# A change to a kernel

A Trainium2 kernel in raw Bass. Each change is traced through the code before it is run; then its result is given, and at the end why.

## The kernel

This version passes the check below. Parts that the changes do not touch are left out, as marked.

~~~python
from contextlib import ExitStack
import concourse.bass as bass
from concourse import mybir
F32 = mybir.dt.float32
I32 = mybir.dt.int32
U32 = mybir.dt.uint32
ALU = mybir.AluOpType
ACT = mybir.ActivationFunctionType
AX_X = mybir.AxisListType.X
P = 128
class Order:
    def __init__(self, eng, sem, visit, per, before=0):
        self.eng, self.sem, self.base, self.per, self.k = eng, sem, before + visit * per, per, 0
# ... lines 14 to 38 left out
    def take(self, *shape, parts=P):
        n = 1
        for s in shape:
            n *= s
        ap = self.tensor[0:parts, self.at:self.at + n]
        self.at += n
        assert self.at <= self.words, ("SBUF is full", self.at, self.words)
        if len(shape) == 2:
            ap = ap.rearrange("p (a b) -> p a b", a=shape[0])
        elif len(shape) == 3:
            ap = ap.rearrange("p (a b c) -> p a b c", a=shape[0], b=shape[1])
        return ap
def repeat(eng, first, last, body):
    body(first)
    with eng.Fori(first + 1, last) as turn:
        body(turn)
# ... lines 55 to 64 left out
B, C, HW = 16, 128, 1024
IMG = 32
NBLK = B * HW // P
KB = HW // P
PAIRS = B // 2
# ... lines 70 to 72 left out
HALO = HW + 2 * IMG
GROUPS = 2
GB = NBLK // GROUPS
# ... lines 76 to 78 left out
TILES0 = -(-(2 * GB + E8 - 1) // RING) * RING
# ... lines 80 to 82 left out
CT = CAP // P
assert CT * P == CAP
DVE_SHARE = 3
EARLY = 5
# ... lines 87 to 94 stand in the diff
CG = 8
NCG = C // CG
EDGE = KER // 2
DX = 2 * IMG - 1
# ... lines 99 to 101 left out
def metaformer(nc, x, se_w1, se_b1, se_w2, se_b2, down_w, gus, moe_wg, moe_w1, moe_w2, moe_w3, moe_b3,
               codebook, conv_bias, gate_w, ffn_w1, ffn_b1, ffn_w2, ffn_b2, out):
    hid = se_w1.shape[0]
    with ExitStack() as ctx:
        sems = {}
        def sem(name):
            if name not in sems:
                sems[name] = ctx.enter_context(nc.semaphore(name))
            return sems[name]
        WORDS = 53200
        arena = Arena(ctx.enter_context(nc.sbuf_tensor("arena", [P, WORDS], F32)), WORDS)
        tp = [ctx.enter_context(nc.psum_tensor(f"tp{i}", [P, 1024], F32)) for i in range(2)]
        zp = [ctx.enter_context(nc.psum_tensor(f"zp{i}", [P, 512], F32)) for i in range(2)]
        gp = [ctx.enter_context(nc.psum_tensor(f"gp{i}", [P, 512], F32)) for i in range(2)]
        xt = arena.take(NBLK, P)
        idle = arena.take(2)
        ident = arena.take(P)
# ... lines 119 to 121 left out
        ln_mean = arena.take(NBLK)
        ln_rstd = arena.take(NBLK)
# ... lines 124 to 138 left out
        slot = arena.take(2, NBLK)
        weight = arena.take(2, NBLK)
        row_id = arena.take(2, NBLK)
        fill = arena.take(ROW_W)
        piece = arena.take(4, ROW_W)
        piece_slot = arena.take(4)
# ... lines 145 to 160 left out
        xs = [arena.take(2, KB, XS_W) for _ in range(2)]
# ... lines 162 to 165 left out
        g2r = [arena.take(2, 8, P) for _ in range(2)]
        zz = [arena.take(2, HW) for _ in range(2)]
        xr = [arena.take(HW) for _ in range(2)]
# ... lines 169 to 171 left out
        zst = arena.take(4, 6)
        zmv = arena.take(2, 2)
# ... lines 174 to 180 stand in the diff
        m3_s = arena.take(E8 * F0)
        tile_in = [arena.take(ROW_W) for _ in range(RING)]
        act_t = [arena.take(FC0, P) for _ in range(2)]
        assert arena.at <= phase + NBLK // 2 * P
        arena.at = phase + NBLK * P
        m2_s = arena.take(E8, FC0, P)
        b3_s = arena.take(E8 * F0)
        tok_t = [arena.take(P) for _ in range(2)]
        act_h = [arena.take(F0) for _ in range(2)]
        act_g = [arena.take(F0) for _ in range(2)]
        y_tile = [arena.take(P) for _ in range(RING)]
        mean_2, rstd_2 = arena.take(2 * KB), arena.take(2 * KB)
        mean_c, rstd_c = ([z[:, KB * u:KB * (u + 1)] for u in range(2)] for z in (mean_2, rstd_2))
        var_c = arena.take(2 * KB)
# ... lines 195 to 205 stand in the diff
        arena.at = phase
        piece_more = arena.take(4, ROW_W)
        more_slot = arena.take(4)
        tn4 = [arena.take(KB, P) for _ in range(2)]
        tnc4 = [arena.take(KB, P) for _ in range(2)]
        fw1 = [arena.take(F1) for _ in range(2)]
        fw2 = [arena.take(FC1, P) for _ in range(2)]
        fb1 = [arena.take(FC1) for _ in range(2)]
        fb2 = [arena.take(P) for _ in range(2)]
        quad_in = [arena.take(QT, ROW_W) for _ in range(CT // QT)]
# ... lines 216 to 222 stand in the diff
        var_r = arena.take(2 * KB)
        st_r = arena.take(2 * KB, 6)
        rsi_r = arena.take(2 * KB)
        rst_r = arena.take(2 * KB)
# ... lines 227 to 243 stand in the diff
        tap_sign = piece[0:KER * KER, 2, 0:P]
# ... lines 245 to 250 stand in the diff
        def pipeline(eng, visit, route=None, aside=None):
            visit(0, 0, True, False, False)
            if aside is not None:
                aside(0)
            visit(1, 1, True, True, False)
            if aside is not None:
                aside(1)
            with eng.Fori(1, 3) as turn:
                visit(2 * turn, 0, True, True, True)
                visit(2 * turn + 1, 1, True, True, True)
            if route is not None:
                route(0)
            visit(6, 0, True, True, True)
            visit(7, 1, True, True, True)
            visit(PAIRS, 0, False, True, True)
            visit(PAIRS + 1, 1, False, False, True)
            if route is not None:
                route(1)
        @block.sync
        def _(sp):
            ld = lambda dst, src: sp.dma_start(dst, src, allow_slow_non_contiguous=True).then_inc(sem("const_in"), 16)
# ... lines 272 to 277 left out
            ld(b2_se, se_b2.rearrange("(h a) -> h a", a=1))
            ld(moe_wg_s, moe_wg)
# ... lines 280 to 289 stand in the diff
                    sp.dma_start(codes[CODES:CODES + P].rearrange("(p a) -> p a", a=1), code_val[:, 0:1],
                                 allow_slow_non_contiguous=True).then_inc(sem("codes_out"), 16)
                    sp.wait_ge(sem("codes_out"), 32)
                    for row in range(KER * KER):
# ... lines 294 to 306 stand in the diff
                             ).then_inc(sem(f"fill_out{m}"), 16)
            def visit(i, s, front, mid, back):
                if front and not (isinstance(i, int) and i == PAIRS - 1):
# ... lines 310 to 317 left out
                if front:
                    for b in range(2):
                        for k in range(KB):
                            sp.wait_ge(sem("g2_ready"), 4 * (2 * i + b) + k // 2 + 1)
                            sp.dma_start(g2r[s][16 * k:16 * k + 16, b].rearrange("a j c -> a j c"), g2n[:, k, :]
                                         ).then_inc(sem("g2r_in"), 16)
                if isinstance(i, int) and i == PAIRS + 1:
                    sp.wait_ge(sem("z_ready"), 8 * PAIRS)
                    for dst, src in ((m1_s, moe_w1), (m3_s, moe_w3)):
                        sp.dma_start(dst.rearrange("p (e f) -> p e f", e=E8), src.rearrange("e d f -> d e f")
                                     ).then_inc(sem("moe_in"), 16)
                if back:
                    m = int(isinstance(i, int))
                    if not (isinstance(i, int) and i == PAIRS + 1):
                        fill_slots(m, (i - 2 - 4 * m) * (TILES0 // 4), TILES0 // 4)
            pipeline(sp, visit, aside=aside)
            sp.wait_ge(sem("lg_ready"), PAIRS)
# ... lines 335 to 345 stand in the diff
                    sp.wait_ge(sem(f"y_out{q}"), 16 * (g * turns + turn))
                    sp.dma_start(tile_in[q], slots[g][bass.ds((turn * RING + q) * P, P), :]
                                 ).then_inc(sem(f"tile_in{q}"), 16)
            rows = E8 * CT // (turns - 1)
            by_token = results.rearrange("(k p s) c -> p k (s c)", p=P, s=2)
# ... lines 351 to 369 stand in the diff
            load_toep(0)
            sp.wait_ge(sem("weighed"), 2)
            def beside(turn, u):
                if isinstance(turn, int):
                    for q in range(RING if turn == 0 else 0):
                        sp.wait_ge(sem(f"y_out{q}"), 16 * turns)
# ... lines 376 to 385 stand in the diff
            with sp.Fori(1, turns // 2) as turn:
                for u in range(2):
                    beside(2 * turn + u, u)
            load_tiles(1, turns - 1)
# ... lines 390 to 400 stand in the diff
                load_toep(g)
            sp.wait_ge(sem("x3_ready"), C // 4)
            def load_expert(e, s):
                for dst, src in ((fw1[s], ffn_w1[bass.ds(e, 1)].rearrange("e d f -> d (e f)")),
# ... lines 405 to 407 left out
                    sp.dma_start(dst, src, allow_slow_non_contiguous=True).then_inc(sem(f"expert_in{s}"), 16)
            load_expert(0, 0)
            load_expert(1, 1)
            for q in range(8):
                sp.wait_ge(sem(f"piece_out{q}"), 16 * sent(3, GB // 2, q))
            per = CT // QT
            def load_quads(pair, s):
                for m in range(per):
                    sp.wait_ge(sem(f"yq_out{m}"), 64 * (2 * pair + s))
                    sp.dma_start(quad_in[m], slots[2][bass.ds((2 * per * pair + per * s + m) * QT * P, QT * P), :]
# ... lines 418 to 420 left out
            with sp.Fori(1, E8 // 2) as pair:
                for s in range(2):
                    sp.wait_ge(sem("yq_ready"), per * (2 * pair - 1 + s))
                    load_expert(2 * pair + s, s)
# ... lines 425 to 436 stand in the diff
            n = [0]
# ... lines 438 to 441 left out
            g.memset(ident, 0.0)
            g.memset(idle, 0.0)
# ... lines 444 to 449 stand in the diff
            for k in range(2):
                g.iota(row_id[:, k, :].bitcast(I32), pattern=[[2 * P, NBLK]], base=k, channel_multiplier=2)
# ... lines 452 to 455 left out
            link(g.iota(tap_sign.bitcast(I32), pattern=[[1, P]], base=0, channel_multiplier=1))
# ... lines 457 to 461 left out
            g.memset(sig[:, :, 0:IMG], 0.0)
# ... lines 463 to 477 left out
            g.memset(t32[:, 4:5], 0.0).then_inc(sem("pool_const"), 1)
            pool.wait_ge(sem("code_idx"), 1)
            for a in range(CODES // P):
                g.indirect_dma_start(code_val[:, a:a + 1], None, codebook.rearrange("(n a) -> n a", a=1),
                                     bass.IndirectOffsetOnAxis(ap=code_idx[:, a:a + 1].bitcast(U32), axis=0),
                                     bounds_check=CODES - 1, oob_is_err=False).then_inc(sem("codes_in"), 16)
            def alone(name, count):
                pool.wait_ge(sem(name), count)
                if not isinstance(count, int):
                    pool.sem_inc(sem("passed"), 1)
            def send(r, q, turn):
                row, place = piece_of(q)
                g.indirect_dma_start(slots[min(r, 2)], bass.IndirectOffsetOnAxis(ap=place.bitcast(U32), axis=0),
# ... lines 491 to 519 stand in the diff
                                     y_tile[q], None, bounds_check=2 * TOKENS - 1, oob_is_err=False
                                     ).then_inc(sem(f"y_out{q}"), 16)
            def piece_out(r, turn, q):
                if q % 2 == 0:
                    alone(f"pieces_made{q // 2 % 2}", (r - 1) * (GB // 2) + turn + 1)
                send(r, q, turn)
# ... lines 526 to 528 left out
            g.memset(toep[0].rearrange("p a b c -> p (a b c)"), 0.0).then_inc(sem("toep_zero"), 1)
            with pool.Fori(0, 2 * GB // RING) as turn:
                for q in range(RING):
                    piece_out(1, RING // 4 * turn + q // 4, q % 4)
# ... lines 533 to 540 left out
            g.memset(toep[1].rearrange("p a b c -> p (a b c)"), 0.0).then_inc(sem("toep_zero"), 1)
# ... lines 542 to 566 left out
        def _(pe):
            t = nc.tensor
            pe.wait_ge(sem("pool_const"), 1)
# ... lines 570 to 572 left out
            t.matmul(gp[0][:, 2 * P:2 * P + E8], ones, moe_wg_s, start=True, stop=True).then_inc(sem("wt_done"), 1)
            pe.wait_ge(sem("w1t_ready"), 1)
            pe.wait_ge(sem("gus_in"), 16)
            for j in range(8):
                dst = tp[j % 2]
# ... lines 578 to 583 left out
            def visit(i, s, front, mid, back):
                c = 1 - s
                def product(j):
# ... lines 587 to 590 left out
                    dst = zp[j % 2][:, 0:2 * P].rearrange("p (b c) -> p b c", b=2)
# ... lines 592 to 595 left out
                    t.matmul(dst, w2t, g2r[c][:, :, j, :], start=False, stop=True).then_inc(sem("z_done"), 1)
# ... lines 597 to 609 left out
                if back:
                    for b in range(2):
# ... lines 612 to 614 left out
                        elif isinstance(i, int):
                            pe.wait_ge(sem("exp_ready"), 8 * PAIRS)
# ... lines 617 to 621 left out
                        if b == 0:
                            pe.wait_ge(sem("g2_ready"), 8 * (i if front else PAIRS))
# ... lines 624 to 645 left out
                if front:
                    pe.wait_ge(sem("xnc_ready"), 2 * i + 2)
                    if not (isinstance(i, int) and i == 0):
                        pe.wait_ge(sem("g2_ready"), 8 * i)
                    t.matmul(gp[0][0:hid, 0:2], w1t_se, xsum, start=True, stop=True).then_inc(sem("se1_done"), 1)
# ... lines 651 to 655 left out
                if front:
# ... lines 657 to 663 left out
                    for b in range(2):
# ... lines 665 to 676 left out
                        for kk in range(4):
                            pe.wait_ge(sem("ee_ready"), 4 * (2 * i + b) + min(4, kk + 2))
                            if b or kk >= 2:
                                pe.wait_ge(sem("g2_ready"), 4 * (2 * i + b) + kk - 1)
                            for k in (2 * kk, 2 * kk + 1):
                                dst = gp[kk % 2][:, 256 * (k % 2):256 * (k % 2) + P + 1]
# ... lines 683 to 687 left out
                                if k < KB - 1:
                                    m = t.matmul(dst[96:P], ee[0:IMG, k + 1, 0:IMG], xs[s][0:IMG, b, k + 1, 0:P + 1],
# ... lines 690 to 694 left out
            def ranks(r):
                pe.wait_ge(sem("picked"), r + 1)
                if r < 2:
                    pe.wait_ge(sem("g2_ready"), (48, 64)[r])
                    pe.wait_ge(sem("lg_ready"), (4, 8)[r])
                else:
                    pe.wait_ge(sem("ranks_read"), r)
# ... lines 702 to 708 stand in the diff
            pe.wait_ge(sem("ranks_read"), 2)
            experts_kept = [pe.alloc_register(f"expert_kept{n}") for n in range(3)]
            def expert_tiles(g):
                te = tile_expert[g].bitcast(I32)
                def up(turn, q, first=False):
# ... lines 714 to 717 left out
                    t.transpose(gp[0][:, 0:P], tile_in[q][:, 0:P], ident).then_inc(sem("tok_t_done"), 1)
# ... lines 719 to 770 left out
            def channels(turn):
                for n in range(8):
                    s, cc = (n // 2) % 2, 4 * (n % 2)
                    if n % 2 == 0:
                        pe.wait_ge(sem(f"toep_in{s}"), 64 * (2 * turn + n // 4 + 1))
                    if not isinstance(turn, int):
                        pe.wait_ge(sem("x3_ready"), 8 * turn)
                    for c in range(4):
# ... lines 779 to 790 stand in the diff
            pe.wait_ge(sem("x3_ready"), C // 4)
            def router(turn):
                for u in range(2):
# ... lines 794 to 796 left out
                    if not isinstance(turn, int):
                        pe.wait_ge(sem("tnc4_ready"), 2 * turn)
                    for k in range(KB):
                        m = t.transpose(tp[u][:, P * k:P * k + P], tn4[u][:, k, :], ident)
# ... lines 801 to 856 left out
            def output(turn):
                for u in range(2):
                    pe.wait_ge(sem("fin_ready"), 2 * turn + u + 1)
# ... lines 860 to 866 left out
        def _(act):
            A = nc.scalar.activation
            def visit(i, s, front, mid, back):
# ... lines 870 to 879 left out
                if front:
                    for b in range(2):
                        act.wait_ge(sem("f1_done"), 2 * i + b + 1)
                        if b == 0 and not (isinstance(i, int) and i < 2):
# ... lines 884 to 887 left out
                z_out(1)
# ... lines 889 to 894 stand in the diff
                    act.wait_ge(sem("lg_done"), i - 1)
                    A(logits[:, bass.ds(2 * KB * (i - 2), 2 * KB), :],
                      gp[1][:, 2 * P:2 * P + 2 * KB * E8].rearrange("p (k e) -> p k e", e=E8), ACT.Copy
# ... lines 898 to 901 left out
                if front:
                    for b in range(2):
                        act.wait_ge(sem("f2_done"), 2 * i + b + 1)
                        if not (isinstance(i, int) and i == 0):
                            act.wait_ge(sem("gram_done"), 8 * i)
                        A(sig[:, b, IMG:IMG + HW], tp[b][:, :], ACT.Copy, accum_out=xsum[:, b:b + 1]
# ... lines 908 to 914 left out
                if front:
                    act.wait_ge(sem("se2_done"), i + 1)
                    A(gatey, gp[0][:, 8:10], ACT.Sigmoid, bias=b2_se).then_inc(sem("gate_ready"), 1)
                    for b in range(2):
                        if b == 0:
                            act.wait_ge(sem("gate_ready"), i + 1)
                        A(sig[:, b, IMG:IMG + HW], sig[:, b, IMG:IMG + HW], ACT.Sigmoid, scale=gatey[:, b:b + 1]
                          ).then_inc(sem("sig_ready"), 1)
                    for b in range(2):
                        for kk in range(4):
# ... lines 925 to 927 left out
                            elif kk == 0 and not (isinstance(i, int) and i == 0):
                                act.wait_ge(sem("at_done"), 8 * i)
                            src = tp[kk // 2][:, 512 * (kk % 2):512 * (kk % 2) + 512].rearrange("p (a w) -> p a w", a=2)
                            A(ee[:, 2 * kk:2 * kk + 2, :], src[:, :, 0:WIN], ACT.Exp, scale=1.0 / C
                              ).then_inc(sem("exp_ready"), 1)
                        z_out(6 + b)
# ... lines 934 to 939 stand in the diff
                A(weight[:, 0, part], top[:, 2, :], ACT.Sigmoid)
                A(weight[:, 1, part], top[:, 2, :], ACT.Sigmoid, scale=-1.0).then_inc(sem("weighed"), 1)
            pipeline(act, visit, weights)
# ... lines 943 to 949 left out
            def tok_t_out(T, u):
                act.wait_ge(sem("tok_t_done"), T + 1)
                A(tok_t[u], gp[0][:, 0:P], ACT.Copy).then_inc(sem("tok_t_ready"), 1)
# ... lines 953 to 964 left out
            def normalise(n, u, k, blocks=KB // 2, before=0):
# ... lines 966 to 968 left out
                blk = blocks * n + k
# ... lines 970 to 986 left out
            def weigh_second(turn):
                for u in range(2):
                    act.wait_ge(sem(f"y_in{u}"), 16 * (KB // 2 + turn + 1))
# ... lines 990 to 1002 left out
            def router(turn):
                act.wait_ge(sem("stats4"), turn + 1)
                for u in range(2):
# ... lines 1006 to 1008 left out
                    for k in range(DVE_SHARE, KB):
                        blk = bass.ds(KB * n + k, 1)
# ... lines 1011 to 1024 left out
            def quad_t_out(Q, u):
                act.wait_ge(sem("quad_t_done"), Q + 1)
                A(quad_t[u], gp[0][:, :], ACT.Copy).then_inc(sem("quad_t_ready"), 1)
# ... lines 1028 to 1051 left out
            for u in range(2):
                act.wait_ge(sem(f"out_done{u}"), 16 * (NBLK // 8))
        @block.vector
        def _(dve):
# ... lines 1056 to 1060 left out
            dve.wait_ge(sem("pool_const"), 1)
# ... lines 1062 to 1073 left out
            v.tensor_copy(w1t, gp[0][:, 0:P]).then_inc(sem("w1t_ready"), 1)
# ... lines 1075 to 1079 left out
            def visit(i, s, front, mid, back):
# ... lines 1081 to 1127 left out
                if back:
                    o = Order(dve, sem("dve_back"), i - 2, 4 + STAT_LINKS + RSQRT_LINKS)
                    blk = 2 * KB * (i - 2)
                    blks = bass.ds(blk, 2 * KB)
# ... lines 1132 to 1141 left out
                    wide = lambda z: z.rearrange("p (k e) -> p k e", e=1).to_broadcast([P, 2 * KB, E8])
# ... lines 1143 to 1147 left out
                    v.tensor_tensor(lg, lg, wide(ln_rstd[:, blks]), ALU.mult).then_inc(sem("lg_ready"), 1)
                    o.end()
                if front:
# ... lines 1151 to 1156 left out
                    for b in range(2):
# ... lines 1158 to 1167 left out
                        if b or not (isinstance(i, int) and i == 0):
                            dve.wait_ge(sem("g2_ready"), 4 * (2 * i + b))
                        for kk in range(4):
                            dve.wait_ge(sem("at_done"), 4 * (2 * i + b) + kk + 1)
                            src = gp[kk % 2][:, :].rearrange("p (a w) -> p a w", a=2)
                            rd = rden[:, 2 * kk:2 * kk + 2]
                            o.link(v.tensor_tensor(rd, src[:, :, P], npad[:, 2 * kk:2 * kk + 2], ALU.add))
                            o.link(v.reciprocal(rd, rd))
                            v.tensor_tensor(g2n[:, 2 * kk:2 * kk + 2, :], src[:, :, 0:P],
                                            rd.rearrange("p (a c) -> p a c", c=1).to_broadcast([P, 2, P]), ALU.mult
                                            ).then_inc(sem("g2_ready"), 1)
                        o.end()
            def aside(n):
                if n == 1:
                    o = Order(dve, sem("dve_taps"), 0, 3)
                    ti = tap_sign.bitcast(I32)
                    o.link(v.tensor_scalar(ti, ti, 1, None, ALU.bitwise_and))
                    o.link(v.tensor_copy(tap_sign, ti))
                    o.link(v.tensor_scalar(tap_sign, tap_sign, 2.0, -1.0, ALU.mult, ALU.add))
# ... lines 1187 to 1192 stand in the diff
                half = slice(GB * (r % 2), GB * (r % 2) + GB)
                wide = lambda z: z.rearrange("p (k e) -> p k e", e=1).to_broadcast([P, GB, E8])
                per_e = lambda z: z.rearrange("p (k e) -> p k e", k=1).to_broadcast([P, GB, E8])
                best, second, gap, pick = (top[:, n, :] for n in range(4))
                work, place, both = (e_tmp[:, n] for n in range(3))
# ... lines 1198 to 1201 left out
                def first_of(value, src, hot):
                    o.link(v.tensor_reduce(value, src, AX_X, ALU.max))
                    o.link(v.tensor_tensor(work, src, wide(value), ALU.is_equal))
# ... lines 1205 to 1212 left out
                v.tensor_tensor(gap, best, second, ALU.subtract).then_inc(sem("gap"), 1)
                v.tensor_tensor(both, e_hot[:, 0], e_hot[:, 1], ALU.add).then_inc(sem("picked"), 1)
# ... lines 1215 to 1272 left out
            def make_pieces(r, turn, u, odd=0):
                blk = bass.ds(GB * (r % 2) + 2 * turn + u, 1)
                first = 2 * u + 4 * odd
                for q in (first, first + 1):
                    before = sent(r, turn - odd, q)
                    if not (isinstance(before, int) and before == 0):
                        dve.wait_ge(sem(f"piece_out{q}"), 16 * before)
                rows, place = (piece, piece_slot) if not odd else (piece_more, more_slot)
                both = slice(2 * u, 2 * u + 2)
# ... lines 1282 to 1338 left out
            def chunk_sum(n, u, turn, part):
                o, blocks = sums[u], KC
                mean, rstd = mean_c[u][:, 0:blocks], rstd_c[u][:, 0:blocks]
                if part == 0:
                    o = sums[u] = Order(dve, sem("dve_sum"), n, SUM_LINKS)
                    dve.wait_ge(sem(f"y_in{u}"), 16 * (turn + 1))
                    o.step(add_expert(n, u, 0, y_in))
                elif part == 1:
                    o.settle()
                    add_expert(n, u, 1, y_in).then_inc(sem("x2_ready"), 1)
# ... lines 1349 to 1372 left out
            with dve.Fori(KB // 2, KB) as turn:
                o = Order(dve, sem("dve_sum"), turn - KB // 2, 4 + STAT_LINKS + RSQRT_LINKS, 2 * KB * SUM_LINKS)
                for u in range(2):
                    n = 2 * turn + u
                    dve.wait_ge(sem(f"y_in{u}"), 16 * (KB // 2 + turn + 1))
# ... lines 1378 to 1380 left out
                    v.tensor_tensor(at, at, y_in8[u][:, :, 1, :], ALU.add).then_inc(sem("x2_ready"), 1)
# ... lines 1382 to 1389 left out
            dve.wait_ge(sem("biased"), NBLK // KB)
# ... lines 1391 to 1399 left out
            dve.wait_ge(sem("x3_ready"), C // 4)
# ... lines 1401 to 1407 left out
            def router(turn, beside=False):
                rows = (lambda j: two_pieces(2, BESIDE * (turn - EARLY) + j, j % 2)) if beside else (lambda j: None)
                o = Order(dve, sem("dve_router"), turn, 2 + STAT_LINKS + RSQRT_LINKS)
                blks = bass.ds(2 * KB * turn, 2 * KB)
# ... lines 1412 to 1426 left out
                for u in range(2):
# ... lines 1428 to 1430 left out
                    for k in range(DVE_SHARE):
                        blk = bass.ds(KB * n + k, 1)
# ... lines 1433 to 1450 left out
            for r, first in ((2, made // 2), (3, 0)):
                with dve.Fori(first, GB // 4) as turn:
# ... lines 1453 to 1455 left out
            def last_bias(pair):
                for n in range(2 * per):
                    Q, u, s = 2 * per * pair + n, n % 2, n // per
                    dve.wait_ge(sem("yq_done"), Q + 1)
                    if n >= 2 or not isinstance(pair, int):
                        dve.wait_ge(sem(f"yq_out{(n - 2) % per}"), 64 * (2 * pair + (n - 2) // per + 1))
                    v.tensor_tensor(y_quad[u], zp[u][:, :].rearrange("p (q c) -> p q c", q=QT),
# ... lines 1463 to 1490 stand in the diff
def kernel(**inputs):
# ... lines 1492 to 1496 left out
    shapes = {'x': (B, C, HW), 'L0_conv_gus': (HW, HW)}
    arrays, args = {}, []
    for name in _INS:
        a = _np.ascontiguousarray(inputs[name])
        a = a.reshape(shapes.get(name, a.shape))
        arrays[f"in_{name}"] = a
        args.append(nc.dram_tensor(f"in_{name}", a.shape, _mybir.dt.from_np(a.dtype), kind="ExternalInput").ap())
    args.append(nc.dram_tensor("out", (B, C, HW), F32, kind="ExternalOutput").ap())
# ... lines 1505 to 1507 left out
~~~

## The check

Each version is built for the chip and then run in the instruction-level simulator with its race detector on. The run must end, and the outputs must be finite and agree with the reference within bounds. A version can fail by a data race, a semaphore race, a deadlock, NaN or inf, wrong values, a read of memory that it has not written, or a refusal by the build. The simulator fills memory that was never written with NaN and refuses most reads of bytes that still belong to an earlier tile. The race detector takes semaphore waits and drains, with what follows from them, as order. Queue order serves between TensorE's matmuls and transposes, except in the row-tile case below; on another engine it does not order a compute instruction's write after an earlier compute instruction's read, whatever the distance. It also counts as data races, when nothing orders them, two engines on one PSUM bank and 32-partition quadrant, reads included; two matmuls from different row tiles of one tiling mode into one bank and quadrant; and two Pool instructions in which different Q7 cores both read or both write the same 16 partitions, the cores being counted from each operand's start partition. A wait on an engine's compute instruction covers its earlier compute instructions. Most reads of SBUF or PSUM bytes last written under another tensor's name are refused, padding included.

## Change 1, to the kernel above

~~~diff
--- before.py
+++ after.py
@@ -87,8 +87,12 @@
 BESIDE = 4
 ROUTE_BESIDE = 6
 QT = 4
+FIN_RING = 4
+FIN_SEMS = (("y_in0", 3 * KB // 2), ("y_in1", 3 * KB // 2), ("yf_in0", 0), ("yf_in1", 0))
 ROW_W = 132
 NOWHERE = 1 << 20
+EARLY_RING = 3
+SENT_FIRST = [len(range(q // 2, GB, EARLY_RING)) if q < 2 * EARLY_RING else 0 for q in range(8)]
 TOKENS = B * HW
 KER = 7
 CODES = 1024
@@ -174,7 +178,7 @@
         zsc = arena.take(2)
         znm = arena.take(2)
         rden = arena.take(KB)
-        centred = arena.take(2, P)
+        piece_early = arena.take(2, ROW_W)
         t32 = arena.take(8)
         arena.at = phase
         m1_s = arena.take(E8 * F0)
@@ -195,11 +199,11 @@
         st_c = arena.take(2 * KB, 6)
         rsi_c = arena.take(2 * KB)
         rst_c = arena.take(2 * KB)
-        toep = [arena.take(12, IMG, CG)]
+        toep = [arena.take(CG, 12, IMG)]
         conv_b = arena.take(P)
         arena.at = phase
         xn = arena.take(NBLK, P)
-        toep.append(arena.take(12, IMG, CG))
+        toep.append(arena.take(CG, 12, IMG))
         y_in8 = [arena.take(KB, 2, P) for _ in range(2)]
         arena.at = routing
         y_in = [arena.take(KB // 2, 2, P) for _ in range(2)]
@@ -216,7 +220,7 @@
         quad_t = [arena.take(QT * P) for _ in range(2)]
         hid_t = [arena.take(FC1, QT * P) for _ in range(2)]
         y_quad = [arena.take(QT, P) for _ in range(2)]
-        y_fin = [arena.take(KB // 2, 2, P) for _ in range(2)]
+        y_fin = [arena.take(KB // 2, 2, P) for _ in range(FIN_RING)]
         fin = [arena.take(KB // 2, P) for _ in range(2)]
         fin_t = [arena.take(KB // 2 * P) for _ in range(2)]
         ln_shift = arena.take(NBLK)
@@ -227,17 +231,15 @@
         def piece_of(q):
             return (piece[:, q:q + 1, :], piece_slot[:, q:q + 1]) if q < 4 else (piece_more[:, q - 4:q - 3, :], more_slot[:, q - 4:q - 3])
         def sent(r, turn, q):
-            halves = GB // 2
-            if r < 2:
-                return r * halves + turn
-            return (2 * halves if q < 4 else 0) + (r - 2) * (halves // 2) + turn // 2
+            if r == 1:
+                return SENT_FIRST[q] + turn
+            return SENT_FIRST[q] + (GB // 2 if q < 4 else 0) + (r - 2) * (GB // 4) + turn // 2
         def scratch(name, *shape):
             return nc.dram_tensor(name, shape, F32, kind="Internal").ap()
         slots = [scratch(f"slots_{g}", TILES0 * P, ROW_W) for g in range(GROUPS)] + [scratch("slots_cap", E8 * CAP, ROW_W)]
         results = scratch("results", 2 * TOKENS, P)
         codes = scratch("codes", CODES + P)
-        by_dist = scratch("by_dist", NCG, KER, DX, CG)
-        taps = scratch("taps", NCG, IMG, KER, IMG, CG)
+        taps = scratch("taps", IMG, C, KER, IMG)
         code_idx = piece[:, 0, 0:8]
         code_val = piece[:, 0, 8:16]
         tap_w = piece[0:KER * KER, 1, 0:P]
@@ -245,6 +247,7 @@
         gus_s = xt[:, 0:8 * KB, :].rearrange("p (j k) c -> p j (k c)", j=8)
         dw_s = xt[:, 64:66, :].rearrange("p a b -> p (a b)")
         w1t = xt[:, 66, :]
+        tap_line = xt[:, NBLK - 2 * KB:NBLK - KB, :].rearrange("p a b -> p (a b)")[:, 0:KER * DX].rearrange("p (a b) -> p a b", a=KER)
         banks = [tp[0][:, 0:512], tp[0][:, 512:1024], tp[1][:, 0:512], tp[1][:, 512:1024],
                  zp[0][:, :], zp[1][:, :], gp[0][:, :], gp[1][:, :]]
         block = ctx.enter_context(nc.Block())
@@ -280,10 +283,6 @@
             ld(gate_s, gate_w.rearrange("e c -> c e"))
             def aside(n):
                 if n == 0:
-                    sp.wait_ge(sem("pool_const"), 1)
-                    sp.dma_start(by_dist.rearrange("g y x c -> (g y x c)").rearrange("(p a w) -> p a w", p=P, a=KER),
-                                 fill[:, 0:DX].rearrange("p (a w) -> p a w", a=1).to_broadcast([P, KER, DX])
-                                 ).then_inc(sem("taps_zero"), 16)
                     sp.wait_ge(sem("codes_in"), 16 * (CODES // P))
                     sp.dma_start(codes[0:CODES].rearrange("(a p) -> p a", p=P), code_val, allow_slow_non_contiguous=True
                                  ).then_inc(sem("codes_out"), 16)
@@ -294,13 +293,6 @@
                         at = code_place(KER - 1 - row // KER, KER - 1 - row % KER)
                         sp.dma_start(tap_w[row:row + 1, :], codes[at:at + P].rearrange("(a c) -> a c", a=1)
                                      ).then_inc(sem("tapw_in"), 16)
-                else:
-                    sp.wait_ge(sem("tapw_ready"), 1)
-                    sp.wait_ge(sem("taps_zero"), 16)
-                    for dy in range(KER):
-                        sp.dma_start(by_dist[:, dy, IMG - 1 - EDGE:IMG + EDGE, :].rearrange("g x c -> x g c"),
-                                     tap_w[KER * dy:KER * dy + KER, :].rearrange("p (g c) -> p g c", c=CG)
-                                     ).then_inc(sem("dist_out"), 16)
             def fill_slots(m, first, rows):
                 sp.dma_start(slots[m].rearrange("(p r) w -> p r w", p=P)[:, bass.ds(first, rows), :],
                              fill.rearrange("p (a w) -> p a w", a=1).to_broadcast([P, rows, ROW_W])
@@ -335,11 +327,6 @@
             sp.dma_start(m2_s, moe_w2.rearrange("e (c f) d -> f e c d", f=P)).then_inc(sem("moe_in"), 16)
             sp.dma_start(b3_s, moe_b3.rearrange("(a e) f -> a (e f)", a=1).partition_broadcast(P)).then_inc(sem("moe_in"), 16)
             fill_slots(1, TILES0 // 4 * 3, TILES0 // 4)
-            sp.wait_ge(sem("dist_out"), 16 * KER)
-            for col in range(IMG):
-                sp.dma_start(taps[:, col].rearrange("g y x c -> g y (x c)"),
-                             by_dist[:, :, IMG - 1 - col:DX - col, :].rearrange("g y x c -> g y (x c)")
-                             ).then_inc(sem("taps_out"), 16)
             turns = TILES0 // RING
             def load_tiles(g, turn):
                 for q in range(RING):
@@ -351,19 +338,19 @@
             def load_results(dst, name, n, u):
                 blocks = dst[u].shape[1]
                 sp.dma_start(dst[u].rearrange("p k s c -> p k (s c)"), by_token[:, bass.ds(blocks * n, blocks), :]
-                             ).then_inc(sem(f"{name}{u}"), 16)
+                             ).then_inc(sem(name), 16)
             def load_toep(g):
                 if g >= 2:
                     sp.wait_ge(sem("conv_done"), CG // 4 * (g - 1))
                 for y in range(4):
-                    src = taps[g].rearrange("i a x c -> i a (x c)")
-                    sp.dma_start(toep[g % 2][IMG * y:IMG * y + IMG, y + 1:y + 1 + KER].rearrange("p a x c -> p a (x c)"), src
+                    src = taps[:, CG * g:CG * g + CG].rearrange("i c a x -> i c (a x)")
+                    sp.dma_start(toep[g % 2][IMG * y:IMG * y + IMG, :, y + 1:y + 1 + KER].rearrange("p c a x -> p c (a x)"), src
                                  ).then_inc(sem(f"toep_in{g % 2}"), 16)
-            for q in range(4):
-                sp.wait_ge(sem(f"piece_out{q}"), 16 * (GB // 2))
+            for q in range(2 * EARLY_RING):
+                sp.wait_ge(sem(f"piece_out{q}"), 16 * SENT_FIRST[q])
             repeat(sp, 0, turns, lambda turn: load_tiles(0, turn))
             for q in range(4):
-                sp.wait_ge(sem(f"piece_out{q}"), 16 * (GB // 2) * 2)
+                sp.wait_ge(sem(f"piece_out{q}"), 16 * sent(1, GB // 2, q))
             sp.dma_start(conv_b, conv_bias.rearrange("(a c) -> a c", a=1).partition_broadcast(P)).then_inc(sem("convb_in"), 16)
             sp.wait_ge(sem("taps_out"), 16 * IMG)
             sp.wait_ge(sem("toep_zero"), 1)
@@ -376,10 +363,10 @@
                 else:
                     sp.wait_ge(sem("x2_ready"), turn - 1)
                 if not (isinstance(turn, int) and turn == 0):
-                    load_results(y_in, "y_in", turn, u)
+                    load_results(y_in, f"y_in{u}", turn, u)
                 load_tiles(1, turn)
                 if isinstance(turn, int) and turn == 0:
-                    load_results(y_in, "y_in", turn, u)
+                    load_results(y_in, f"y_in{u}", turn, u)
                 fill_slots(2, rows * turn, rows)
             for u in range(2):
                 beside(u, u)
@@ -390,11 +377,11 @@
             for q in range(RING):
                 sp.wait_ge(sem(f"y_out{q}"), 16 * turns * GROUPS)
             for u in range(2):
-                load_results(y_in8, "y_in", KB + u, u)
+                load_results(y_in8, f"y_in{u}", KB + u, u)
             with sp.Fori(KB // 2 + 1, KB) as turn:
                 for u in range(2):
                     sp.wait_ge(sem("x2_ready"), KB + 2 * turn + u - 1)
-                    load_results(y_in8, "y_in", 2 * turn + u, u)
+                    load_results(y_in8, f"y_in{u}", 2 * turn + u, u)
             sp.wait_ge(sem("toep_zero"), 2)
             load_toep(1)
             for g in range(2, NCG):
@@ -425,12 +412,12 @@
                     load_quads(pair, s)
             for m in range(per):
                 sp.wait_ge(sem(f"yq_out{m}"), 64 * E8)
-            for u in range(2):
-                load_results(y_fin, "yf_in", u, u)
-            with sp.Fori(1, NBLK // 8) as turn:
-                for u in range(2):
-                    sp.wait_ge(sem("fin_ready"), 2 * turn + u - 1)
-                    load_results(y_fin, "yf_in", 2 * turn + u, u)
+            for j in range(FIN_RING):
+                load_results(y_fin, FIN_SEMS[j][0], j, j)
+            with sp.Fori(1, NBLK // 4 // FIN_RING) as turn:
+                for j in range(FIN_RING):
+                    sp.wait_ge(sem("fin_ready"), FIN_RING * (turn - 1) + j + 1)
+                    load_results(y_fin, FIN_SEMS[j][0], FIN_RING * turn + j, j)
         @block.gpsimd
         def _(pool):
             g = nc.gpsimd
@@ -444,6 +431,7 @@
             g.memset(ones, 1.0)
             g.memset(fill, 0.0)
             g.memset(carry, 0.0)
+            g.memset(tap_line.rearrange("p a b -> p (a b)"), 0.0)
             link(g.memset(piece.rearrange("p a b -> p (a b)"), 0.0))
             link(g.iota(code_idx.bitcast(I32), pattern=[[P * 1337 % CODES, 8]], base=0, channel_multiplier=1337 % CODES))
             g.iota(fill[:, P:P + 1].bitcast(I32), pattern=[[0, 1]], base=NOWHERE, channel_multiplier=0)
@@ -491,29 +479,32 @@
                                      row[:, 0, :], None, bounds_check=slots[min(r, 2)].shape[0] - 1, oob_is_err=False
                                      ).then_inc(sem(f"piece_out{q}"), 16)
             pool.wait_ge(sem("fill_out0"), 16 * 4)
-            pool.wait_ge(sem("dist_out"), 16 * KER)
+            pool.wait_ge(sem("taps_made"), 1)
             pool.wait_ge(sem("slots_ready"), 1)
-            def first_rows(turn):
-                blks = bass.ds(2 * turn, 2)
-                wide = lambda z: z.rearrange("p (b c) -> p b c", c=1).to_broadcast([P, 2, P])
-                g.tensor_tensor(centred, xt[:, blks, :], wide(ln_mean[:, blks]), ALU.subtract
-                                ).then_inc(sem("rows_own"), 1)
-                pool.wait_ge(sem("rows_own"), 3 * turn + 1)
-                for b in range(2):
-                    blk = bass.ds(2 * turn + b, 1)
-                    both = slice(2 * b, 2 * b + 2)
-                    if not isinstance(turn, int):
-                        for q in (2 * b, 2 * b + 1):
-                            pool.wait_ge(sem(f"piece_out{q}"), 16 * turn)
-                    g.tensor_tensor(piece[:, both, 0:P], centred[:, b:b + 1, :].to_broadcast([P, 2, P]),
-                                    ln_rstd[:, blk].rearrange("p (b c) -> p b c", c=1).to_broadcast([P, 2, P]), ALU.mult)
-                    g.tensor_copy(piece[:, both, P:P + 1].bitcast(I32), row_id[:, :, blk].bitcast(I32))
-                    g.tensor_copy(piece_slot[:, both].rearrange("p (k a) -> p k a", a=1).bitcast(I32),
-                                  slot[:, :, blk].bitcast(I32)).then_inc(sem("rows_own"), 1)
-                    alone("rows_own", 3 * turn + 2 + b)
-                    for q in (2 * b, 2 * b + 1):
-                        send(0, q, turn)
-            repeat(pool, 0, GB // 2, first_rows)
+            def first_rows(n):
+                u = n % EARLY_RING
+                rows = piece[:, 2 * u:2 * u + 2] if u < 2 else piece_early
+                for q in (2 * u, 2 * u + 1):
+                    if n >= EARLY_RING:
+                        pool.wait_ge(sem(f"piece_out{q}"), 16 * (n // EARLY_RING))
+                g.tensor_scalar(rows[:, :, 0:P], xt[:, n:n + 1, :].to_broadcast([P, 2, P]),
+                                ln_mean[:, n:n + 1], ln_rstd[:, n:n + 1], ALU.subtract, ALU.mult)
+                g.tensor_copy(rows[:, :, P:P + 1].bitcast(I32), row_id[:, :, n:n + 1].bitcast(I32)
+                              ).then_inc(sem("rows_own"), 1)
+            def first_sends(n):
+                u = n % EARLY_RING
+                rows = piece[:, 2 * u:2 * u + 2] if u < 2 else piece_early
+                pool.wait_ge(sem("rows_own"), n + 1)
+                for k in range(2):
+                    g.indirect_dma_start(slots[0], bass.IndirectOffsetOnAxis(ap=slot[:, k, n:n + 1].bitcast(U32), axis=0),
+                                         rows[:, k, :], None, bounds_check=slots[0].shape[0] - 1, oob_is_err=False
+                                         ).then_inc(sem(f"piece_out{2 * u + k}"), 16)
+            first_rows(0)
+            first_rows(1)
+            for n in range(GB):
+                first_sends(n)
+                if n + 2 < GB:
+                    first_rows(n + 2)
             def result_out(visit, q):
                 alone("y_ready", RING * visit + q + 1)
                 g.indirect_dma_start(results, bass.IndirectOffsetOnAxis(ap=tile_in[q][:, P:P + 1].bitcast(U32), axis=0),
@@ -702,7 +693,13 @@
                 mask_r = e_tmp[:, 2].rearrange("p k e -> p (k e)")
                 t.matmul(gp[0][:, :], upper, mask_r, start=True, stop=True)
                 t.matmul(gp[1][:, :], ones, mask_r, start=True, stop=True).then_inc(sem("ranked"), 1)
-            pipeline(pe, visit)
+            def aside(n):
+                if n == 1:
+                    pe.wait_ge(sem("tapw_ready"), 1)
+                    pe.wait_ge(sem("g2_ready"), 16)
+                    t.transpose(gp[0][:, 0:KER * KER], tap_w, ident[0:KER * KER, 0:KER * KER]).then_inc(sem("tapt_done"), 1)
+                    pe.wait_ge(sem("taps_made"), 1)
+            pipeline(pe, visit, aside=aside)
             ranks(1)
             turns = TILES0 // RING
             pe.wait_ge(sem("moe_in"), 64)
@@ -779,12 +776,12 @@
                         chan = 32 * turn + 4 * n + c
                         dst = banks[n][:, P * c:P * c + P]
                         src = xn[:, :, bass.ds(chan, 1)].rearrange("p k c -> p (k c)")
-                        w = toep[s].rearrange("p a x c -> p (a x) c")
-                        t.matmul(dst, w[:, P:2 * P, cc + c], src, start=True, stop=True)
+                        w = toep[s].rearrange("p c a x -> p c (a x)")[:, cc + c]
+                        t.matmul(dst, w[:, P:2 * P], src, start=True, stop=True)
                         dk, sk = (z.rearrange("p (b k) -> p b k", b=B) for z in (dst, src))
-                        t.matmul(dk[:, :, 0:KB - 1], w[:, 0:P, cc + c], sk[:, :, 1:KB], start=False, stop=True,
+                        t.matmul(dk[:, :, 0:KB - 1], w[:, 0:P], sk[:, :, 1:KB], start=False, stop=True,
                                  skip_group_check=True)
-                        m = t.matmul(dk[:, :, 1:KB], w[:, 2 * P:3 * P, cc + c], sk[:, :, 0:KB - 1], start=False, stop=True,
+                        m = t.matmul(dk[:, :, 1:KB], w[:, 2 * P:3 * P], sk[:, :, 0:KB - 1], start=False, stop=True,
                                      skip_group_check=True)
                     m.then_inc(sem("conv_done"), 1)
             repeat(pe, 0, NCG // 4, channels)
@@ -889,6 +886,8 @@
                 if back:
                     for b in range(2):
                         act.wait_ge(sem("d1_done"), 2 * (i - 2) + b + 1)
+                        if b == 0 and isinstance(i, int) and i == PAIRS + 1:
+                            act.wait_ge(sem("taps_out"), 16 * IMG)
                         A(xt[:, bass.ds(2 * KB * (i - 2) + KB * b, KB), :], tp[b][:, :].rearrange("p (k c) -> p k c", k=KB),
                           ACT.Copy).then_inc(sem("xt_ready"), 1)
                         z_out(2 + b)
@@ -934,6 +933,12 @@
                 else:
                     z_out(6)
                     z_out(7)
+                if not isinstance(i, int):
+                    act.wait_ge(sem("taps_made"), 1)
+                    for n in range(IMG // 4):
+                        col = IMG // 4 * (i - 2) + n
+                        act.dma_start(taps[bass.ds(col, 1)].rearrange("i c y x -> (i c) y x"),
+                                      tap_line[:, :, bass.ds(IMG - 1 - col, IMG)]).then_inc(sem("taps_out"), 16)
             def weights(r):
                 act.wait_ge(sem("gap"), r + 1)
                 part = slice(GB * (r % 2), GB * (r % 2) + GB)
@@ -1187,6 +1192,9 @@
                     o.end()
                     dve.wait_ge(sem("tapw_in"), 16 * KER * KER)
                     v.tensor_tensor(tap_w, tap_w, tap_sign, ALU.mult).then_inc(sem("tapw_ready"), 1)
+                    dve.wait_ge(sem("tapt_done"), 1)
+                    v.tensor_copy(tap_line[:, :, IMG - 1 - EDGE:IMG + EDGE],
+                                  gp[0][:, 0:KER * KER].rearrange("p (y x) -> p y x", y=KER)).then_inc(sem("taps_made"), 1)
             route_links = [0]
             def route(r, beside=lambda j: None):
                 o = Order(dve, sem("dve_route"), 1, route_links[-1])
@@ -1463,28 +1471,28 @@
                                     fb2[s].rearrange("p (a c) -> p a c", a=1).to_broadcast([P, QT, P]), ALU.add
                                     ).then_inc(sem("yq_ready"), 1)
             repeat(dve, 0, E8 // 2, last_bias)
-            def final_sum(turn, u):
-                n = 2 * turn + u
+            def final_sum(turn, j):
+                n, u = FIN_RING * turn + j, j % 2
                 o = Order(dve, sem("dve_final"), n, 1)
-                dve.wait_ge(sem(f"yf_in{u}"), 16 * (turn + 1))
-                if not (isinstance(turn, int) and turn == 0):
+                dve.wait_ge(sem(FIN_SEMS[j][0]), 16 * (turn + 1 + FIN_SEMS[j][1]))
+                if not (isinstance(turn, int) and turn == 0 and j < 2):
                     dve.wait_ge(sem("fin_t_done"), n - 1)
                 for k in range(KC):
-                    last = v.scalar_tensor_tensor(out=fin[u][:, k, :], in0=y_fin[u][:, k, 0, :],
+                    last = v.scalar_tensor_tensor(out=fin[u][:, k, :], in0=y_fin[j][:, k, 0, :],
                                                   scalar=weight[:, 0, bass.ds(KC * n + k, 1)],
                                                   in1=flat(xt[:, bass.ds(KC * n + k, 1), :]), op0=ALU.mult, op1=ALU.add)
                 o.link(last)
                 for k in range(KC):
-                    last = v.scalar_tensor_tensor(out=fin[u][:, k, :], in0=y_fin[u][:, k, 1, :],
+                    last = v.scalar_tensor_tensor(out=fin[u][:, k, :], in0=y_fin[j][:, k, 1, :],
                                                   scalar=weight[:, 1, bass.ds(KC * n + k, 1)],
                                                   in1=fin[u][:, k, :], op0=ALU.mult, op1=ALU.add)
                 last.then_inc(sem("fin_ready"), 1)
                 o.end()
-            for u in range(2):
-                final_sum(0, u)
-            with dve.Fori(1, NBLK // 8) as turn:
-                for u in range(2):
-                    final_sum(turn, u)
+            for j in range(FIN_RING):
+                final_sum(0, j)
+            with dve.Fori(1, NBLK // 4 // FIN_RING) as turn:
+                for j in range(FIN_RING):
+                    final_sum(turn, j)
 _INS = ['x', 'L0_conv_se_w1', 'L0_conv_se_b1', 'L0_conv_se_w2', 'L0_conv_se_b2', 'L0_conv_down_w', 'L0_conv_gus',
         'L0_ffn_Wg', 'L0_ffn_W1', 'L0_ffn_W2', 'L0_ffn_W3', 'L0_ffn_b3', 'L1_conv_codebook', 'L1_conv_bias',
         'L1_ffn_gate_w', 'L1_ffn_w1', 'L1_ffn_b1', 'L1_ffn_w2', 'L1_ffn_b2']
~~~

### Trace

1. Hunks in order.
- Constants: FIN_RING=4, FIN_SEMS, EARLY_RING=3, SENT_FIRST.
- `centred` (2×128 words) becomes `piece_early` (2×132); t32 moves by 8 words.
- toep layout becomes (CG, 12, IMG); y_fin goes from 2 to 4 buffers.
- `sent` is rewritten. by_dist is removed, taps becomes [IMG, C, KER, IMG], and `tap_line` is a view of xt blocks 112..119.
- SP: the by_dist DMAs, a pool_const wait, taps_zero, dist_out and the taps copies go. load_results takes a full semaphore name. load_toep, the piece_out waits and the y_fin loop change.
- Pool: memset of tap_line, wait on taps_made, and first_rows/first_sends on piece_out0..5.
- PE: aside(1) transposes tap_w into gp[0]; conv weight slices change.
- ACT: taps DMAs, and a taps_out wait before the xt write at i=9.
- DVE: copy into tap_line; final_sum on a ring of four.

2. Counts of SENT_FIRST. GB=64. range(0,64,3) has 22 items, range(1,64,3) has 21, range(2,64,3) has 21; the sum is 64. q=6,7 give 0. For r=1, `SENT_FIRST[q] + turn` starts at 22 or 21, the early sends of that slot. For r≥2, 32 is added for q<4, then 16 per round. SP's last wait is sent(3,32,q) = SF+32+16+16 for q<4 and SF+32 for q≥4, which matches two rounds of 16.

3. Tap line values. Row 7y+x of tap_w becomes column 7y+x after the transpose, [49,128] to [128,49], with a 49×49 identity. The DVE copy lands in columns 28..34 of 63. The taps DMA for col takes 31-col for 32 columns, as by_dist did. Visits 2..5 are the non-int ones: four visits of eight DMAs, col = 8*(i-2)+n = 0..31. taps_out reaches 512, the value that SP and ACT await.

4. Does ACT overwrite tap_line while DMAs read it? xt blocks 112..119 are written at i=9, b=0 (16*7=112), and `act.wait_ge(sem("taps_out"), 16 * IMG)` stands in front. The gus, dw and w1t views end at block 66. Pool's memset precedes pool_const, for which DVE waits before writing. No overlap remains.

5. gp[0] and deadlock. PE's aside(1) waits g2_ready 16, which is 4·2·2, all DVE reads of visits 0 and 1. It then waits taps_made before visit 2 writes gp[0], so DVE's read is covered. DVE reaches its aside after visit 1, which needs PE's visit 1; SP's tap_w loads follow codes_in in aside(0). ACT awaits taps_made at the end of i=2, when DVE and PE can both have passed their asides. No cycle appears in the printed lines.

6. Removed SP wait on pool_const: does `fill` lose its order? SP's visit 0 waits for g2_ready from DVE, which has `dve.wait_ge(sem("pool_const"), 1)`. fill_slots in later visits is therefore ordered behind the fill memset.

7. Toeplitz layout. The source is [32, 8, 224]; the destination rows y+1..y+7 by 32 are contiguous inside each channel, 224 words. The weights `w[:, P:2 * P]` are a unit-step 128×128 slice. The values are the old ones with the channel moved outward.

8. Final ring. y_in0 and y_in1 ended at 12 loads each: the last earlier wait is 16*(4+7+1)=192. The base 3*KB//2=12 agrees, so turn 0 awaits 208. yf_in0/1 start at 0. SP reloads buffer j for n=4*turn+j after fin_ready 4*(turn-1)+j+1, which is the final_sum that read it. Turns 1..7 end at n=31. At n=2 the wait on fin_t_done is 1, guarding fin[0]. The 2048 extra words cannot be totalled because many sizes are left out.

9. Pool early ring, slot order. n=0 and n=1 are prepared, then sends 0, rows 2, sends 1, rows 3. At n=3, u=0, piece_out0 and 1 are awaited at 16; at n=63, u=0, at 16*21=336. Each reuse follows the prior DMA. The direct index `slot[:, k, n:n+1]` is [128,1], written before slots_ready. tap_w in piece is free, because taps_made follows tapt_done. The rows_own count n+1 covers both the tensor_scalar and the tensor_copy of block n.

10. Are all bytes that the early sends read written? The send reads `rows[:, k, :]`, 132 words. For u<2, rows lie in piece, and `g.memset(piece.rearrange(...), 0.0)` clears all 4×132 words. For u=2, rows is piece_early. Its writers are the tensor_scalar into `rows[:, :, 0:P]`, words 0..127, and the tensor_copy into `rows[:, :, P:P + 1]`, word 128. Words 129, 130 and 131 of both rows have no writer.

11. Could another line clear them? The name is new, so unchanged lines cannot use it, and the added lines hold only the tap_line memset. Its bytes could be set only through another arena view at the same address. The printed overlay views of the same stage (m1_s, m3_s, m2_s) are loaded around that time, so an overlap with them would itself clash with rows in use. The old `centred` had no padding and needed no clearing. Left-out takes prevent an exact address, but no printed line writes these words.

12. First trip that meets it: n=2, after first_sends(1), in first_sends(2). The DMA reads three unwritten words per row on 128 partitions and scatters them into slots[0]; load_tiles then brings them into tile_in. No printed arithmetic uses columns 129..131, so the output might stay finite, but the read itself is of memory never written.

13. Weighing: semaphore counts, the tap path, the convolution layout and the final ring close. The fault left is piece_early's padding, read at block 2 on every schedule. It would turn harmless only if an unseen overlay had written those words or the check ignored copied padding. Forecast: a refused read of unwritten memory.

Verdict before the run: it reads memory that it has not written, or goes out of bounds (chance of passing: 27 in 100).

### Result

The version read memory that it had not written, or went out of bounds.

~~~text
RuntimeError: Attempt to read data for sbuf tensor arena (id: 6) accessed memory that's partially uninitialized
~~~

## Trying a fix

Steps 10 to 12 found it. The message's `arena (id: 6)` is "partially uninitialized" because `first_sends(2)` reads 132-word rows of `piece_early` with 129 words written. A repair that keeps the 132-word send from `piece_early` must write words 129 to 131; Pool's constants already do so for `piece`, so the clear belongs there.

~~~diff
--- before.py
+++ after.py
@@ -433,4 +433,5 @@
             g.memset(carry, 0.0)
             g.memset(tap_line.rearrange("p a b -> p (a b)"), 0.0)
+            g.memset(piece_early.rearrange("p a b -> p (a b)"), 0.0)
             link(g.memset(piece.rearrange("p a b -> p (a b)"), 0.0))
             link(g.iota(code_idx.bitcast(I32), pattern=[[P * 1337 % CODES, 8]], base=0, channel_multiplier=1337 % CODES))
~~~

The clear writes all 264 words once, and the later row writes leave words 129 to 131 alone, so every send reads written bytes. It stands before the linked memset of `piece`, which likely orders it before Pool's own row writes. No space or semaphore count changes. What remains is an unseen overlay on `piece_early`, or a second fault in the tap path or the enlarged `y_fin` stage that the early stop hid. Chance of passing: 83 in 100.

The patched version passed the check.

The run confirms that clearing `piece_early` once, before any row is written, is enough for the check; it was not run on a chip. The patch cures the fault: the padding is now really written. It gives up no overlap and no part of the change, and adds one Pool memset. The message names only the arena. The pass, with this clear as the only difference, shows that the unwritten words were those of `piece_early`. The order before Pool's row writes does not need the left-out `link`: the memset of `t32` that raises `pool_const` comes after the clear, DVE waits for `pool_const`, and Pool waits for DVE's `taps_made` before it writes a row.

## Why change 1 failed

The deciding rule, that memory never written may as a rule not be read, is the check's own. Before the change the early rows were sent only from `piece`, cleared whole. On a chip the scatter would carry stale words into `slots[0]` and on into `tile_in`; the printed readers take `tile_in[q][:, 0:P]` and `tile_in[q][:, P:P + 1]`, never the padding, so by the printed lines only the checker objects.

The trace in hindsight. The forecast was right, and steps 10 and 12 decided it. The recounts hold: 22, 21 and 21 sends make 64; the last guard at `n` = 63 is 16*21 = 336; `taps_out` reaches 16*32 = 512; `y_in0` at turn 0 of the final sum awaits 16*13 = 208. Steps 5, 8 and 11 leaned on left-out lines, for deadlock, for arena space and for an overlay that might have written the padding. The result settles the overlay doubt, and the patched version, which keeps the rest of the change, settles the other two for the simulator.

To carry over. When a change moves rows sent whole by DMA into a new staging buffer, compare the width of the send with the columns that are written, and check that every remaining word is either written before the send, as the clearing did for the old buffer, or left out of it.
